# A change to a kernel

A Trainium2 kernel in raw Bass. Each change is traced through the code before it is run; then its result is given, and at the end why.

## The inputs

From the reference program:

~~~python
kernel_name = 'mk_hybrid_d2_jaxref_r4_2a8d07'
~~~

The reference program's inputs, by name, type and shape:

~~~text
L0_attn_a_x: float32 [2, 2048, 256]
L0_attn_a_W_in: float32 [256, 512]
L0_attn_a_W_xproj: float32 [256, 128]
L0_attn_a_W_dt: float32 [64, 256]
L0_attn_a_b_dt: float32 [256]
L0_attn_a_W_out: float32 [256, 256]
L0_attn_a_b_out: float32 [256]
L0_attn_a_W_res: float32 [256, 32]
L0_attn_a_A_log: float32 [16]
L0_attn_b_attn_W: float32 [256, 512]
L0_attn_b_attn_b: float32 [512]
L0_attn_b_freq_W: float32 [512, 64]
L0_attn_b_freq_b: float32 [64]
L0_attn_b_out_W: float32 [128, 256]
L0_attn_b_out_b: float32 [256]
L0_attn_b_proj_W: float32 [256, 256]
L0_attn_b_proj_b: float32 [256]
L0_attn_b_identity: float32 [256]
L0_ffn_slot_init: float32 [64, 256]
L0_ffn_w1: float32 [512, 128]
L0_ffn_b1: float32 [128]
L0_ffn_w2: float32 [128, 64]
L0_ffn_b2: float32 [64]
L0_ffn_tau: float32 [1]
L0_ffn_Wih: float32 [768, 256]
L0_ffn_Whh: float32 [768, 256]
L0_ffn_bih: float32 [768]
L0_ffn_bhh: float32 [768]
L0_ffn_wq: float32 [256, 64]
L0_ffn_bq: float32 [64]
L0_ffn_wk: float32 [256, 64]
L0_ffn_bk: float32 [64]
L0_ffn_wv: float32 [256, 256]
L0_ffn_bv: float32 [256]
L0_ffn_ln_g: float32 [256]
L0_ffn_ln_b: float32 [256]
L0_ffn_wvp: float32 [256, 256]
L0_ffn_bvp: float32 [256]
L0_ffn_wo: float32 [256, 256]
L0_ffn_bo: float32 [256]
L1_attn_a_W_in: float32 [1024, 256]
L1_attn_a_conv_w: float32 [512, 4]
L1_attn_a_conv_b: float32 [512]
L1_attn_a_k_ssm: float32 [512, 1024]
L1_attn_a_D_skip: float32 [512]
L1_attn_a_W_out: float32 [256, 512]
L1_attn_b_Wq: float32 [256, 256]
L1_attn_b_Wk: float32 [256, 256]
L1_attn_b_Wv: float32 [256, 256]
L1_attn_b_Wo: float32 [256, 256]
L1_ffn_W1: float32 [1024, 256]
L1_ffn_b1: float32 [1024]
L1_ffn_W2: float32 [256, 1024]
L1_ffn_b2: float32 [256]
~~~

## The kernel

This version passes the check below. Parts that the changes do not touch are left out, as marked.

~~~python
import numpy as np
from contextlib import ExitStack
import concourse.bass as bass
from concourse import mybir
F32 = mybir.dt.float32
I32 = mybir.dt.int32
ACT = mybir.ActivationFunctionType
ALU = mybir.AluOpType
AX = mybir.AxisListType
P = 128
B, T, D = 2, 2048, 256
NT = B * T // P
TB = T // P
KD = D // P
# ... lines 15 to 27 left out
    def sb(self, name, shape, dt=F32):
        return self.stack.enter_context(self.nc.sbuf_tensor(f"{self.name}_{name}", shape, dt))
    def ps(self, name, shape):
        return self.stack.enter_context(self.nc.psum_tensor(f"{self.name}_{name}", shape, F32))
# ... lines 32 to 34 left out
def load_phase(nc, env):
    ins = env["ins"]
    with Phase(nc, "load") as ph:
        loaded = ph.sem("loaded")
        filled = ph.sem("filled")
        with nc.Block() as block:
# ... lines 41 to 46 left out
            def _(pool):
                nc.gpsimd.memset(env["ones"][:, :], 1.0).then_inc(filled, 1)
# ... lines 49 to 59 left out
def layernorm_phase(nc, env, name, natural=None, measured=False, early=None):
# ... lines 61 to 73 left out
        loaded = ph.sem("loaded")
# ... lines 75 to 79 left out
            def _(sp):
                if early is not None:
                    loads = early(sp, loaded)
                    sp.wait_ge(loaded, 16 * loads)
            @block.vector
            def _(dve):
                def moments(q):
                    if not measured:
                        for t in quarter(q):
                            nc.vector.bn_stats(stats[:, t, :], x[:, t, :]).then_inc(stats_done, 1)
                    for t in quarter(q):
                        if not measured:
                            dve.wait_ge(stats_done, t + 1)
                        nc.vector.bn_aggr(mv[:, t, :], stats[:, t, :]).then_inc(mv_done, 1)
                def normalized(q):
                    tiles = slice(q * QT, (q + 1) * QT)
                    dve.wait_ge(rstd_done, q + 1)
                    nc.vector.scalar_tensor_tensor(shift[:, tiles], mv[:, tiles, 0], -1.0, rstd[:, tiles], ALU.mult, ALU.mult).then_inc(shift_done, 1)
                    for t in quarter(q)[0::2]:
                        nc.vector.tensor_scalar(xn[:, t, :], x[:, t, :], mv[:, t, 0:1], rstd[:, t:t + 1], ALU.subtract, ALU.mult).then_inc(xn_vector, 1)
                moments(0)
                moments(1)
                for q in range(QUARTERS):
                    normalized(q)
                    if q + 2 < QUARTERS:
                        moments(q + 2)
            @block.scalar
            def _(act):
                nc.scalar.preload_act_table_set(EXP_LN)
                def roots(q):
                    tiles = slice(q * QT, (q + 1) * QT)
                    act.wait_ge(mv_done, (q + 1) * QT)
                    nc.scalar.activation(lnv[:, tiles], mv[:, tiles, 1], ACT.Ln, bias=env["ln_eps"][:, 0:1]).then_inc(ln_done, 1)
                    act.wait_ge(ln_done, q + 1)
                    nc.scalar.activation(rstd[:, tiles], lnv[:, tiles], ACT.Exp, scale=-0.5).then_inc(rstd_done, 1)
                def normalized(q):
                    act.wait_ge(shift_done, q + 1)
                    for t in quarter(q)[1::2]:
                        nc.scalar.activation(xn[:, t, :], x[:, t, :], ACT.Identity, scale=rstd[:, t:t + 1], bias=shift[:, t:t + 1]).then_inc(xn_scalar, 1)
                def turned(g):
                    act.wait_ge(tp_done, g + 1)
                    for k in range(KD):
                        last = nc.scalar.activation(xnT[:, k, g * (G * P):(g + 1) * (G * P)], tp[g % 2][k][:, :], ACT.Copy)
                    last.then_inc(tp_free, 1)
                roots(0)
                for q in range(QUARTERS):
                    if q + 1 < QUARTERS:
                        roots(q + 1)
                    normalized(q)
                    for g in range(max(q - 1, 0) * PER_Q, q * PER_Q):
                        turned(g)
                for g in range((QUARTERS - 1) * PER_Q, GROUPS):
                    turned(g)
            @block.tensor
            def _(pe):
                for g in range(GROUPS):
                    if g >= 2:
                        pe.wait_ge(tp_free, g - 1)
                    pe.wait_ge(xn_vector, (g + 1) * (G // 2))
                    pe.wait_ge(xn_scalar, (g + 1) * (G // 2))
                    for k in range(KD):
                        for t in range(g * G, (g + 1) * G):
                            last = nc.tensor.transpose(tp[g % 2][k][:, (t % G) * P:(t % G + 1) * P], xn[:, t, k * P:(k + 1) * P], env["ident"][:, :])
                    last.then_inc(tp_done, 1)
N, R = 16, 64
E = 4
J = D // E
CS = 32
PAD = 2 * CS
EPS_PHASE = 1e-10
EPS_MAG = 1e-8
LN2 = float(np.log(2.0))
H_START = 0.01
def scan_inputs_phase(nc, env):
    ins, xnT, table, gate = env["ins"], env["xnT"], env["table"], env["gate"]
    TURNS = TB
    DH = P
    TU = T // 4
    with Phase(nc, "prep") as ph:
        w_in = ph.sb("w_in", [P, KD, 2 * D])
# ... lines 160 to 172 stand in the diff
        poly = [ph.sb(f"poly{k}", [P, B * D]) for k in range(6)]
        small = ph.sb("small", [P, B * D])
        dts = ph.sb("dts", [P, B, E, 2, J])
        xr0 = ph.sb("xr0", [P, TU])
# ... lines 177 to 183 stand in the diff
        p_t1 = ph.ps("p_t1", [P, 4, P])
        loaded, rep_done, zeroed, pad_done = ph.sem("loaded"), ph.sem("rep_done"), ph.sem("zeroed"), ph.sem("pad_done")
        xt_done, in_done, xz_done = ph.sem("xt_done"), ph.sem("in_done"), ph.sem("xz_done")
        silu_done, gate_done = ph.sem("silu_done"), ph.sem("gate_done")
        r_done, r_copied, dt_done = ph.sem("r_done"), ph.sem("r_copied"), ph.sem("dt_done")
        abs_done, exp_done, log_done = ph.sem("abs_done"), ph.sem("exp_done"), ph.sem("log_done")
        poly_done, soft_done, dts_done = ph.sem("poly_done"), ph.sem("soft_done"), ph.sem("dts_done")
        tab_done, tab_copied, stored = ph.sem("tab_done"), ph.sem("tab_copied"), ph.sem("stored")
        unit_done, root_done, merged = ph.sem("unit_done"), ph.sem("root_done"), ph.sem("merged")
        scratch = env["scratch"]
        with nc.Block() as block:
            @block.sync
            def _(sp):
# ... lines 197 to 204 stand in the diff
                sp.wait_ge(pad_done, 16 * B)
                sp.sem_inc(stored, 16)
                with sp.Fori(0, TURNS) as i:
                    sp.wait_ge(dts_done, i + 3)
                    for b in range(B):
                        sp.dma_start(scratch[b, bass.ds(i * P, P), :], dts[:, b, :, :, :]).then_inc(stored, 16)
                sp.wait_ge(stored, TURNS * 16 * B + 16)
            @block.gpsimd
# ... lines 213 to 218 stand in the diff
                        for q, src in ((c, w_xp[:, k, R + c:R + 2 * N:2]), (2 + c, w_res[:, k, c:2 * N:2]),
                                       (4 + c, w_xp[:, k, R + 2 * N + c:R + 4 * N:2])):
                            nc.gpsimd.tensor_copy(w_rep[:, k, q, :, :], src.unsqueeze(2).to_broadcast([P, N, E])).then_inc(rep_done, 1)
                with pool.Fori(0, TURNS) as i:
                    pool.wait_ge(xz_done, i * B + 1)
                    for b in range(B):
                        nc.gpsimd.tensor_copy(xt[:, b, :, :], xnT[:, :, bass.ds(i * P + b * T, P)]).then_inc(xt_done, 1)
# ... lines 226 to 270 stand in the diff
                        i = pair * 2 + s
                        nc.scalar.preload_act_table_set(SILU)
# ... lines 273 to 284 stand in the diff
                        nc.scalar.activation(table[:, bass.ds(i * P, P), 4:6].rearrange("p t q -> p q t"), p_t1[:, 0:2, :], ACT.Copy).then_inc(tab_copied, 1)
                        act.wait_ge(dt_done, i + 1)
                        nc.scalar.activation(absx[:, :], p_dt[:, :], ACT.Abs).then_inc(abs_done, 1)
                        act.wait_ge(abs_done, i + 1)
                        act.wait_ge(dts_done, i + 2)
                        nc.scalar.activation(e[:, :], absx[:, :], ACT.Exp, scale=-1.0).then_inc(exp_done, 1)
                        act.wait_ge(exp_done, i + 1)
                        nc.scalar.activation(big[:, :], e[:, :], ACT.Ln, bias=env["ones"][:, 0:1]).then_inc(log_done, 1)
                for u in range(T // TU):
                    act.wait_ge(unit_done, 4 * u + 4)
                    nc.scalar.activation(xrs[:, :], xsq[:, :], ACT.Ln, scale=2.0 ** 40).then_inc(root_done, 1)
                    act.wait_ge(root_done, 2 * u + 1)
                    nc.scalar.activation(xrs[:, :], xrs[:, :], ACT.Exp, scale=-0.5, bias=env["unit_bias"][:, 0:1]).then_inc(root_done, 1)
            @block.vector
            def _(dve):
                dve.sem_inc(dts_done, 2)
                with dve.Fori(0, TURNS // 2) as pair:
                    for s in range(2):
                        i = pair * 2 + s
                        dve.wait_ge(exp_done, i + 1)
                        nc.vector.tensor_scalar(poly[0][:, :], e[:, :], -0.25, 1.0 / 3.0, ALU.mult, ALU.add).then_inc(poly_done, 1)
                        dve.wait_ge(poly_done, i * 8 + 1)
                        nc.vector.scalar_tensor_tensor(poly[1][:, :], poly[0][:, :], -1.0, e[:, :], ALU.mult, ALU.mult).then_inc(poly_done, 1)
                        dve.wait_ge(poly_done, i * 8 + 2)
                        nc.vector.scalar_tensor_tensor(poly[2][:, :], poly[1][:, :], 0.5, e[:, :], ALU.add, ALU.mult).then_inc(poly_done, 1)
                        dve.wait_ge(poly_done, i * 8 + 3)
                        nc.vector.tensor_scalar(poly[3][:, :], poly[2][:, :], -1.0, 1.0, ALU.mult, ALU.add).then_inc(poly_done, 1)
                        nc.vector.tensor_scalar(small[:, :], e[:, :], 0.02, None, ALU.is_lt).then_inc(poly_done, 1)
                        dve.wait_ge(poly_done, i * 8 + 5)
                        nc.vector.tensor_tensor(poly[4][:, :], poly[3][:, :], e[:, :], ALU.mult).then_inc(poly_done, 1)
                        dve.wait_ge(poly_done, i * 8 + 6)
                        dve.wait_ge(log_done, i + 1)
                        dve.sem_inc(merged, 1)
                        nc.vector.copy_predicated(big[:, :], small[:, :].bitcast(I32), poly[4][:, :]).then_inc(poly_done, 1)
                        dve.wait_ge(poly_done, i * 8 + 7)
                        dve.wait_ge(stored, i * (16 * B) + 16)
                        nc.vector.scalar_tensor_tensor(
# ... lines 322 to 328 stand in the diff
                dve.wait_ge(tab_copied, 2 * TURNS + 2)
                for u in range(T // TU):
                    xr = [table[:, u * TU:(u + 1) * TU, 2 + c] for c in range(2)]
                    if u:
                        dve.wait_ge(soft_done, 2 * u)
                    nc.vector.tensor_scalar(xr0[:, :], xr[0], EPS_PHASE, None, ALU.add).then_inc(unit_done, 1)
                    nc.vector.tensor_tensor(xsq[:, :], xr[1], xr[1], ALU.mult).then_inc(unit_done, 1)
                    dve.wait_ge(unit_done, 4 * u + 2)
                    nc.vector.tensor_tensor(xrs[:, :], xr0[:, :], xr0[:, :], ALU.mult).then_inc(unit_done, 1)
                    dve.wait_ge(unit_done, 4 * u + 3)
                    nc.vector.tensor_tensor(xsq[:, :], xsq[:, :], xrs[:, :], ALU.add).then_inc(unit_done, 1)
                    dve.wait_ge(root_done, 2 * u + 2)
                    nc.vector.tensor_tensor(xr[0], xr0[:, :], xrs[:, :], ALU.mult).then_inc(soft_done, 1)
                    nc.vector.tensor_tensor(xr[1], xr[1], xrs[:, :], ALU.mult).then_inc(soft_done, 1)
DVE_STEP = ["c0", "c1", "w0", "w1", "sq0", "sq1", "r2", "n2", "bx0", "bx1", "uw0", "uw1", "h0", "h1", "nh", "hp", "dot", "dl", "F", "s", "V"]
ACT_STEP = ["al", "l", "M", "ln2", "E", "rsq", "L1", "R", "th2", "l2", "mag", "lnh", "nsq", "lm", "lnn", "ru", "rs", "cm"]
PE_STEP = ["carrier", "y"]
STEPS = {"dve": (DVE_STEP, "h0"), "act": (ACT_STEP, "l2"), "pe": (PE_STEP, "carrier")}
def scan_phase(nc, env):
    ins, table, gate, gated = env["ins"], env["table"], env["gate"], env["xnT"]
    scratch = env["scratch"]
    NCH, CHUNKS = T // CS, 8
    YS, MASKS = CS // 4, 8
    TAB_STEP = 2
    SHIFT = 2.0 ** 10
    FINAL = {who: CS * len(order) for who, (order, _) in STEPS.items()}
    CLEARS = len(STEPS)
    LEAVERS = len(STEPS)
    with Phase(nc, "scan") as ph:
        step_in = ph.sb("step_in", [P, 2, CS, 2, J])
        tab = ph.sb("tab", [P, 2, CS, 6])
        c_masked = ph.sb("c_masked", [P, 2, CS, 2, 8])
        y_mask = ph.sb("y_mask", [P, 8])
        mean_mat = ph.sb("mean_mat", [P, 32])
        eps_row = ph.sb("eps_row", [1, 3])
        h_start = ph.sb("h_start", [P, 2])
        a_neg, a_log, a_pos = ph.sb("a_neg", [P, 1]), ph.sb("a_log", [P, 1]), ph.sb("a_pos", [P, 1])
        alpha = ph.sb("alpha", [P, 2, J])
        hb = ph.sb("hb", [P, 2, 3, J])
        c, w, sq, uw, bx, V = (ph.sb(n, [P, 2, J]) for n in ("c", "w", "sq", "uw", "bx", "V"))
        r2, n2, rsq, R, th2, nh, lm, dl, mag, ru, F, cm = (
            ph.sb(n, [P, J]) for n in ("r2", "n2", "rsq", "R", "th2", "nh", "lm", "dl", "mag", "ru", "F", "cm"))
        act_ps = [ph.ps(f"act_ps{k}", [P, 512]) for k in range(2)]
        lr, E2, ln2 = (act_ps[0][:, q * J:(q + 1) * J] for q in range(3))
        M, L1, l2, lnh = (act_ps[1][:, q * J:(q + 1) * J] for q in range(4))
        hs, products = ph.sb("hs", [P, 2]), ph.sb("products", [P, 2])
        squares, nsq, lnn = act_ps[1][:, 256:259], act_ps[1][:, 260:261], act_ps[0][:, 260:261]
        dot, s_, rs = (ph.sb(n, [P, 1]) for n in ("dot", "s", "rs"))
        p_car = [ph.ps(f"p_car{k}", [P, 512]) for k in range(2)]
        p_y = [ph.ps(f"p_y{k}", [P, 512]) for k in range(2)]
        const, start, a_ready, h_ready = ph.sem("const"), ph.sem("start"), ph.sem("a_ready"), ph.sem("h_ready")
        dma_in = [ph.sem(f"dma_in{k}") for k in range(2)]
        tab_in, mask_in, bx_first, al_first = ph.sem("tab_in"), ph.sem("mask_in"), ph.sem("bx_first"), ph.sem("al_first")
        y_out, left, cleared, taken = ph.sem("y_out"), ph.sem("left"), ph.sem("cleared"), ph.sem("taken")
        counts = [{who: ph.sem(f"{who}_steps{par}") for who in STEPS} for par in range(2)]
        DMAS = B * E
        def after(engine, who, name, par, k):
            if k < 0:
                par, k = 1 - par, CS - 1
            engine.wait_ge(counts[par][who], k * len(STEPS[who][0]) + STEPS[who][0].index(name) + 1)
        def before_step_0(engine, who):
            order, first = STEPS[who]
            engine.sem_inc(counts[1][who], FINAL[who] - (len(order) - order.index(first)))
        def leave(engine, k):
            if k == 1:
                engine.sem_inc(left, 1)
        def following(par, k):
            return (par, k + 1) if k < CS - 1 else (1 - par, 0)
        with nc.Block() as block:
            @block.sync
            def _(sp):
                sp.dma_start(y_mask[:, :], ins["c_y_mask"]).then_inc(const, 16)
                sp.dma_start(mean_mat[:, :], ins["c_mean"]).then_inc(const, 16)
                sp.dma_start(h_start[:, :], ins["c_h_start"]).then_inc(const, 16)
                a_src = ins["L0_attn_a_A_log"].unsqueeze(1).to_broadcast([N, E])
                for b in range(B):
                    sp.dma_start(a_log[b * N * E:(b + 1) * N * E, :], a_src).then_inc(const, 16)
                def load(par, t0):
                    for b in range(B):
                        for e in range(E):
                            src = scratch[b, bass.ds(t0, CS), e * 2 * J:(e + 1) * 2 * J].unsqueeze(0).to_broadcast([N, CS, 2 * J])
                            dst = step_in[b * N * E + e:(b + 1) * N * E:E, par, :, :, :].rearrange("p t f j -> p t (f j)")
                            sp.dma_start(dst, src).then_inc(dma_in[par], 16)
                load(0, 0)
                sp.sem_inc(cleared, CLEARS)
                with sp.Fori(0, NCH // CHUNKS) as i:
                    for q in range(CHUNKS):
# ... lines 416 to 419 left out
                        sp.sem_inc(taken, 1)
# ... lines 421 to 430 left out
            def _(pe):
# ... lines 432 to 438 left out
                def epsilon(slot, start=True):
                    nc.tensor.matmul(p_car[slot][:, 0:3], env["ones"][0:1, :], eps_row[:, :], start=start, stop=not start)
# ... lines 441 to 445 left out
                pe.sem_inc(counts[1]["pe"], 1)
                epsilon(0)
                with pe.Fori(0, NCH // CHUNKS) as i:
                    for q in range(CHUNKS):
# ... lines 450 to 452 left out
                        pe.sem_inc(taken, 1)
# ... lines 454 to 467 left out
            def _(act):
# ... lines 469 to 475 left out
                def op(par, dst, src, func, **kw):
                    nc.scalar.activation(dst, src, func, **kw).then_inc(counts[par]["act"], 1)
# ... lines 478 to 496 left out
                def copy_table(par, t0):
                    nc.scalar.activation(tab[:, par, :, :], table[:, bass.ds(t0, CS), :], ACT.Copy).then_inc(tab_in, 1)
# ... lines 499 to 509 left out
                with act.Fori(0, NCH // CHUNKS) as i:
                    for q in range(CHUNKS):
                        par, n = q % 2, i * CHUNKS + q
                        act.wait_ge(cleared, (n + 1) * CLEARS)
                        act.sem_inc(taken, 1)
                        for k in range(CS):
# ... lines 516 to 533 left out
                            after(act, "act", "E", par, k)
                            op(par, L1[:, :], E2[:, :], ACT.Ln, bias=1.0)
                            after(act, "act", "L1", par, k)
                            op(par, R[:, :], L1[:, :], ACT.Exp, scale=-1.0)
                            after(act, "act", "R", par, k)
                            op(par, th2[:, :], R[:, :], ACT.Square, scale=2.0, bias=-1.0)
# ... lines 540 to 542 left out
            def _(dve):
# ... lines 544 to 570 left out
                def output(par, t0, k):
                    t, cols = k + 1 - YS, slice(4 * (k + 1 - YS), 4 * (k + 1))
                    after(dve, "pe", "y", par, k)
                    nc.vector.tensor_tensor(
                        gated[:, :, :].rearrange("p h (b t) -> p (h b) t", b=B)[:, :, bass.ds(t0 + t, YS)],
                        p_y[par][:, cols].rearrange("p (t m) -> p m t", m=4),
                        gate[:, :, :, :].rearrange("p h b t -> p (h b) t")[:, :, bass.ds(t0 + t, YS)], ALU.mult).then_inc(y_out, 1)
# ... lines 578 to 591 left out
                with dve.Fori(0, NCH // CHUNKS) as i:
                    for q in range(CHUNKS):
# ... lines 594 to 596 left out
                        dve.sem_inc(taken, 1)
                        for k in range(CS):
# ... lines 599 to 614 left out
                            if k == CS - 1:
                                dve.wait_ge(dma_in[nxt], (i * (CHUNKS // 2) + (q + 1) // 2 + 1) * (DMAS * 16))
                                dve.wait_ge(tab_in, n + 2)
                                dve.sem_inc(taken, 1)
# ... lines 619 to 624 left out
                            after(dve, "act", "R", par, k)
                            for comp in range(2):
                                after(dve, "dve", f"uw{comp}", par, k)
                                stt(sem, hb[:, slot, 2 - comp, :], R[:, :], 0.5, uw[:, comp, :], ALU.subtract, ALU.mult, accum_out=hs[:, comp:comp + 1])
# ... lines 629 to 632 left out
    ins, x, gated, stats = env["ins"], env["x"], env["xnT"], env["ln_stats"]
# ... lines 634 to 638 left out
        loaded, biased, o_done, added, measured = (ph.sem(n) for n in ("loaded", "biased", "o_done", "added", "measured"))
# ... lines 640 to 674 left out
def recurrence_layer(nc, env):
    layernorm_phase(nc, env, "ln_a")
    with Phase(nc, "rec") as ph:
        env["table"] = ph.sb("table", [P, T + PAD, 6])
        env["gate"] = ph.sb("gate", [P, 2, B, T])
# ... lines 680 to 683 left out
DQ, DH = D // 4, D // 2
# ... lines 685 to 702 left out
def route_phase(nc, env, name):
    ins, xnT, xn, alphaT = env["ins"], env["xnT"], env["xn"], env["alphaT"]
    G = 4
    GROUPS_R = NT // G
    with Phase(nc, name) as ph:
# ... lines 708 to 711 left out
        bias1 = ph.sb("bias1", [DH, 1])
        hT = ph.sb("hT", [DH, 2, G * P])
# ... lines 714 to 731 left out
        with nc.Block() as block:
# ... lines 733 to 739 left out
            def _(pe):
# ... lines 741 to 757 left out
                for g in range(GROUPS_R):
# ... lines 759 to 761 left out
                    nc.tensor.matmul(p_l[g % 2][:, 0:G * SLOTS], env["ones"][0:1, :], b2[:, :, :], start=True, stop=False)
# ... lines 763 to 767 left out
                for g in range(GROUPS_R):
# ... lines 769 to 777 left out
                    for t in tiles(g):
                        nc.tensor.matmul(p_s[b][0:SLOTS, 0:D], alpha[:, t, :], xn[:, t, :], start=False, stop=False)
                        nc.tensor.matmul(p_s[b][0:SLOTS, D:D + 1], alpha[:, t, :], env["ones"][:, 0:1], start=False, stop=False)
# ... lines 781 to 844 left out
def slot_phase(nc, env, name):
    ins, slots, sums, values = env["ins"], env["slots"], env["slot_sums"], env["slot_values"]
    W = {"wihT": ("c_WihT", 3 * D), "whhT": ("c_WhhT", 3 * D), "wq": ("L0_ffn_wq", DQ), "wk": ("L0_ffn_wk", DQ),
         "wv": ("L0_ffn_wv", D), "wvp": ("L0_ffn_wvp", D), "wo": ("L0_ffn_wo", D)}
    with Phase(nc, name) as ph:
# ... lines 850 to 865 left out
        loaded, done, sub = ph.sem("loaded"), ph.sem("done"), ph.sem("sub")
# ... lines 867 to 869 left out
        with nc.Block() as block:
# ... lines 871 to 885 left out
            def _(pe):
                pe.wait_ge(loaded, 16 * DMAS)
                def transposes(name, dst, src, n=KD):
                    chain.before(pe, name)
                    for k in range(n):
                        last = nc.tensor.transpose(dst[:, k * P:(k + 1) * P], src[:, k * P:(k + 1) * P], env["ident"][:, :])
                    last.then_inc(done, 1)
                def product(dst, lhsT, rhs, bias=None, first=True, last=True):
                    for k in range(KD):
                        m = nc.tensor.matmul(dst, lhsT(k), rhs(k), start=(first and k == 0), stop=(last and bias is None and k == KD - 1))
                    if bias is not None:
                        m = nc.tensor.matmul(dst, env["ones"][0:1, :], bias, start=False, stop=last)
# ... lines 898 to 977 left out
    ins, x, alphaT, values, stats = env["ins"], env["x"], env["alphaT"], env["slot_values"], env["ln_stats"]
# ... lines 979 to 981 left out
        loaded, o_done, added, measured = (ph.sem(n) for n in ("loaded", "o_done", "added", "measured"))
# ... lines 983 to 1010 left out
def slot_layer(name, measured):
    def phase(nc, env):
        with Phase(nc, name) as ph:
# ... lines 1014 to 1017 left out
            with Phase(nc, name + "_in") as ph_in:
# ... lines 1019 to 1021 left out
                w1, w2 = ph_in.sb("w1", [P, 2 * KD, DH]), ph_in.sb("w2", [DH, SLOTS])
                b1, b2, tau = ph_in.sb("b1", [DH, 1]), ph_in.sb("b2", [1, G, SLOTS]), ph_in.sb("tau", [P, 1])
# ... lines 1024 to 1044 left out
GT = 512
# ... lines 1046 to 1050 left out
def mix_start_phase(nc, env):
    ins, xnT, parts, mix, mix_bias = env["ins"], env["xnT"], env["parts"], env["mix"], env["mix_bias"]
    with Phase(nc, "mix0") as ph:
# ... lines 1054 to 1065 left out
        with nc.Block() as block:
# ... lines 1067 to 1075 left out
            def _(pe):
# ... lines 1077 to 1090 left out
                pe.sem_inc(f_done, 1)
                with pe.Fori(0, NG // 2) as i:
                    for s in range(2):
                        n = i * 2 + s
                        pe.wait_ge(q_copied, n * KD + KD)
                        for h in range(KD):
                            for k in range(KD):
                                last = nc.tensor.matmul(p_q[s][h][:, :], w_q[:, k, h * P:(h + 1) * P], xnT[:, k, bass.ds(n * GT, GT)],
# ... lines 1099 to 1106 left out
            def _(act):
# ... lines 1108 to 1114 left out
                act.sem_inc(q_copied, 2 * KD)
                act.sem_inc(f_copied, 2)
                for b in range(B):
                    with act.Fori(0, NG // B // 2) as i:
                        for s in range(2):
# ... lines 1120 to 1125 left out
                            act.sem_inc(taken, 1)
                            nc.scalar.activation(parts[:, 0, b, bass.ds((i * 2 + s) * GT + LEAD, GT)], p_f[s][:, :], ACT.Copy).then_inc(f_copied, 1)
def mix_levels_phase(nc, env):
    ins, parts, mix, mix_bias, q_out = env["ins"], env["parts"], env["mix"], env["mix_bias"], env["q_out"]
    GP = GT // P
# ... lines 1131 to 1143 left out
        loaded, bias_done = ph.sem("loaded"), ph.sem("bias_done")
# ... lines 1145 to 1282 left out
    ins, x, xnT, q_out, stats = env["ins"], env["x"], env["xnT"], env["q_out"], env["ln_stats"]
# ... lines 1284 to 1293 left out
        loaded, biased, v_done, v_copied, q_done, y_done, o_done, added, measured = (
            ph.sem(n) for n in ("loaded", "biased", "v_done", "v_copied", "q_done", "y_done", "o_done", "added", "measured"))
# ... lines 1296 to 1411 left out
def ternary_phase(nc, env, name):
    ins, x, xnT = env["ins"], env["x"], env["xnT"]
    GP = GT // P
    with Phase(nc, name) as ph:
# ... lines 1416 to 1434 left out
        with nc.Block() as block:
            @block.tensor
            def _(pe):
                chain.before(pe, "total")
                nc.tensor.matmul(p_h[0][:, 0:2], env["ones"][:, :], sums[:, :], start=True, stop=True).then_inc(first, 1)
                chain.after(pe, "q0")
                for n in range(NG):
# ... lines 1442 to 1451 left out
                    for g in range(GP):
                        if n:
                            pe.wait_ge(added, (n - 1) * GP + g + 1)
                        nc.tensor.matmul(p_o[g][:, 0:D], env["ones"][0:1, :], b2[:, :], start=True, stop=False)
# ... lines 1456 to 1563 left out
CH = 2 * D
# ... lines 1565 to 1567 left out
NB = 256
# ... lines 1569 to 1574 left out
CU = CT // 2
CW = CU * P
def long_filter_phase(nc, env):
    ins, spectra, forward = env["ins"], env["filter_spectra"], env["forward"]
    with Phase(nc, "filter") as ph:
# ... lines 1580 to 1584 left out
        with nc.Block() as block:
# ... lines 1586 to 1606 left out
            def _(dve):
                nc.vector.tensor_tensor(taps[0:1, 0, :], taps[0:1, 0, :], skip[:, :], ALU.add).then_inc(skip_added, 1)
                for l in range(LAGS):
                    dve.wait_ge(k_copied, 4 * min(l + 1, KB))
                    for mt in range(2):
                        for c in range(2):
                            minus = (mt + c) % 2 == 0
                            dst, shifted = (turned if c else spectra[:, :, :, 0, :])[:, l, mt, :], k_spec[:, max(l - 1, 0), mt, 1 - c, :]
                            if l == 0:
                                nc.vector.tensor_copy(dst, k_spec[:, l, mt, c, :]).then_inc(summed, 1)
                            elif l == KB:
                                nc.vector.tensor_scalar(dst, shifted, -1.0 if minus else 1.0, None, ALU.mult).then_inc(summed, 1)
                            else:
                                nc.vector.tensor_tensor(dst, k_spec[:, l, mt, c, :], shifted, ALU.subtract if minus else ALU.add).then_inc(summed, 1)
# ... lines 1621 to 1623 left out
def convolution_phase(nc, env):
    ins, x, xnT = env["ins"], env["x"], env["xnT"]
# ... lines 1626 to 1629 left out
    with Phase(nc, "conv") as ph:
        w_in = ph.sb("w_in", [P, KD, 2 * CH])
# ... lines 1632 to 1640 left out
        gate = ph.sb("gate", [P, CU, NB])
# ... lines 1642 to 1644 left out
        loaded, zeroed = ph.sem("loaded"), ph.sem("zeroed")
# ... lines 1646 to 1649 left out
        g_done, gate_done, i_done, y_done, o_done, added = (ph.sem(n) for n in ("g_done", "gate_done", "i_done", "y_done", "o_done", "added"))
# ... lines 1651 to 1659 left out
        with nc.Block() as block:
            @block.sync
            def _(sp):
                sp.dma_start(w_in[:, :, :], k_tiles(ins["c_conv_W_inT"])).then_inc(loaded, 16)
# ... lines 1664 to 1668 left out
            def _(pool):
                nc.gpsimd.memset(zeros[:, :, :], 0.0).then_inc(zeroed, 1)
            @block.tensor
            def _(pe):
                pe.wait_ge(loaded, 16 * DMAS)
                def project(n, first, dst):
                    h, b, i = place(n)
                    for ct in range(CU):
                        ch = first + h * CW + ct * P
                        for k in range(KD):
                            last = nc.tensor.matmul(dst[:, ct, :], w_in[:, k, ch:ch + P], xnT[:, k, b * T + i * NB:b * T + (i + 1) * NB],
                                                    start=(k == 0), stop=(k == KD - 1))
                    return last
                for n in range(-2, UNITS + 1):
                    if inside(n - 1):
# ... lines 1684 to 1692 left out
                        if n - 1:
                            pe.wait_ge(gate_done, n - 1)
# ... lines 1695 to 1716 left out
                    if inside(n - 1):
# ... lines 1718 to 1721 left out
                        for t in range(BT):
                            for k in range(CU):
                                last = nc.tensor.matmul(p_o[:, t, :], gate[:, k, t * P:(t + 1) * P], w_out[:, h * CU + k, :], start=(k == 0), stop=(k == CU - 1))
                        last.then_inc(o_done, 1)
            @block.scalar
            def _(act):
                nc.scalar.preload_act_table_set(SILU)
                act.wait_ge(loaded, 16 * DMAS)
                act.wait_ge(zeroed, 1)
                for n in range(-2, UNITS + 1):
                    if inside(n + 1):
                        act.wait_ge(filtered, (n + 2) * (CU * HALO))
                        nc.scalar.activation(u[:, :, :], u[:, :, :], ACT.Silu).then_inc(u_done, 1)
                    if inside(n - 1):
# ... lines 1736 to 1738 left out
                        nc.scalar.activation(gate[:, :, :], p_g[:, :, :], ACT.Silu).then_inc(gate_done, 1)
# ... lines 1740 to 1771 left out
            def _(dve):
                dve.wait_ge(loaded, 16 * DMAS)
                def gated(n):
                    dve.wait_ge(i_done, n + 1)
                    dve.wait_ge(gate_done, n + 1)
                    nc.vector.tensor_tensor(gate[:, :, :], p_i[:, :, :], gate[:, :, :], ALU.mult).then_inc(y_done, 1)
# ... lines 1778 to 1842 left out
HEADS, HD = 16, 16
THETA = 10000.0
PARTS = 3
HG = 4
GROUPS = B * HEADS // HG
TERMS = [(0, 0), (0, 1), (0, 2), (1, 0), (1, 1), (2, 0)]
ROWS = len(TERMS) * HD
VW = 32
BF16 = mybir.dt.bfloat16
def attention_inputs_phase(nc, env):
    ins, xnT, v, scratch = env["ins"], env["xnT"], env["v"], env["qk_scratch"]
# ... lines 1854 to 1856 left out
    with Phase(nc, "qkv") as ph:
# ... lines 1858 to 1871 left out
        with nc.Block() as block:
            @block.sync
            def _(sp):
                for m in range(M):
                    g, b, i, u = place(m)
                    sp.wait_ge(low_done, m + 1)
                    dst = scratch[u // 2, b, :, u % 2 * P:(u % 2 + 1) * P, i * GT:(i + 1) * GT].rearrange("r p t -> p r t")
                    sp.dma_start(dst, parts[:, m % SLOTS_P, :, :]).then_inc(stored[m % SLOTS_P], 16)
# ... lines 1880 to 1957 left out
def attention_phase(nc, env):
    ins, v, out, scratch = env["ins"], env["v"], env["attended"], env["qk_scratch"]
    CHUNKS = T // GT
    GP = GT // P
# ... lines 1962 to 1987 left out
    for it in range(GROUPS):
# ... lines 1989 to 2002 left out
    with Phase(nc, "attn") as ph:
# ... lines 2004 to 2018 left out
        ps = ph.ps("ps", [P, 8, GT])
        loaded, filled, masked, ones_done, cast = (ph.sem(n) for n in ("loaded", "filled", "masked", "ones_done", "cast"))
# ... lines 2021 to 2027 left out
        with nc.Block() as block:
            @block.sync
            def _(sp):
                def load(it, h):
                    k, b, first = slot(it, h), it // (GROUPS // B), (it % (GROUPS // B) * HG + h) * HD
                    for w, dst in enumerate((qT, kT)):
                        for n, term in enumerate(TERMS):
                            src = scratch[w, b:b + 1, term[w], first:first + HD, :].rearrange("o d t -> d o t")
                            sp.dma_start(dst[n * HD:(n + 1) * HD, k:k + 1, :], src).then_inc(qk_in[k], 16)
                def move_rows(it):
                    sp.wait_ge(top_copied, it + 1)
                    for r in range(PARTS):
                        for h0, h1 in row_runs(it):
                            dst = qT[ROWS + r:ROWS + r + 1, slot(it, h0):slot(it, h0) + h1 - h0, :].rearrange("o h t -> o (h t)")
                            sp.dma_start(dst, top_rows[h0 * TB:h1 * TB, r, :]).then_inc(top_in, 16)
# ... lines 2043 to 2079 left out
            def _(pe):
# ... lines 2081 to 2112 left out
                def scores(it, n, pair):
# ... lines 2114 to 2117 left out
                    for h in (2 * pair, 2 * pair + 1):
                        dst = ps[:, h, :]
                        k = kT[:, slot(it, h), kt * P:(kt + 1) * P]
                        q = qT[:, slot(it, h), c * GT + off:(c + 1) * GT]
                        last = nc.tensor.matmul(dst[:, off:], k, q, start=True, stop=kt < GP * c)
                        if kt >= GP * c:
                            last = nc.tensor.matmul(dst[:, off:off + P], ident[:, :], mask[:, 1, :], start=False, stop=True)
# ... lines 2125 to 2172 left out
            def _(act):
# ... lines 2174 to 2177 left out
                nc.scalar.activation(kT[ROWS:ROWS + PARTS, :, :], env["ones"][ROWS:ROWS + PARTS, 0:1].unsqueeze(2).to_broadcast([PARTS, SLOTS_QK, T]), ACT.Copy).then_inc(ones_done, 1)
# ... lines 2179 to 2204 left out
            def _(dve):
# ... lines 2206 to 2236 left out
                def divide(chunk):
# ... lines 2238 to 2245 left out
                    dst = out[:, b * TB + c * GP:b * TB + (c + 1) * GP, hg * (HG * HD):(hg + 1) * (HG * HD)].rearrange("p g (h d) -> p g h d", d=HD)
                    nc.vector.tensor_tensor(dst, turned[:, :, :, 0:HD], inv[:, :, :].unsqueeze(3).to_broadcast([P, GP, HG, HD]), ALU.mult).then_inc(top_read, 1)
# ... lines 2248 to 2262 left out
    ins, x, y, stats = env["ins"], env["x"], env["attended"], env["ln_stats"]
# ... lines 2264 to 2269 left out
        loaded, t_done, yt_done, o_done, added, measured = (ph.sem(n) for n in ("loaded", "t_done", "yt_done", "o_done", "added", "measured"))
# ... lines 2271 to 2340 left out
def host_layout(**inputs):
# ... lines 2342 to 2344 left out
    b, n, e = p // (N * E), p // E % N, p % E
    m = np.arange(8)
    arrays["c_y_mask"] = ((e[:, None] % 2 == m // 4) & (e[:, None] // 2 == m // 2 % 2) & (b[:, None] == m % 2)).astype(np.float32)
    arrays["c_mean"] = ((p[:, None] % 32) // E == np.arange(32) // E).astype(np.float32) / np.float32(D)
    phase = np.linspace(0.0, 2.0 * np.pi * (1.0 - 1.0 / N), N)[n]
# ... lines 2350 to 2380 left out
def program(nc, env):
    with ExitStack() as stack:
        for name, shape in (("x", [P, NT, D]), ("xnT", [P, KD, NT * P]), ("ident", [P, P]),
                            ("ln_stats", [P, NT, 6]), ("ln_eps", [P, 1]), ("ones", [P, P]), ("unit_bias", [P, 1])):
            env[name] = stack.enter_context(nc.sbuf_tensor(name, shape, F32))
        env["scratch"] = nc.dram_tensor("scan_scratch", (B, T + PAD, 2 * D), F32, kind="Internal").ap()
# ... lines 2387 to 2396 left out
    ins = {name: nc.dram_tensor(name, a.shape, mybir.dt.from_np(a.dtype), kind="ExternalInput").ap() for name, a in arrays.items()}
# ... lines 2398 to 2400 left out
~~~

## The check

Each version is built for the chip and then run in the instruction-level simulator with its race detector on. The run must end, and the outputs must be finite and agree with the reference within bounds. A version can fail by a data race, a semaphore race, a deadlock, NaN or inf, wrong values, a read of memory that it has not written, or a refusal by the build. The simulator fills memory that was never written with NaN and refuses most reads of bytes that still belong to an earlier tile.

## Change 1, to the kernel above

~~~diff
--- before.py
+++ after.py
@@ -160,13 +160,12 @@
         w_xp = ph.sb("w_xp", [P, KD, R + 4 * N])
         w_res = ph.sb("w_res", [P, KD, 2 * N])
         w_rep = ph.sb("w_rep", [P, KD, 6, N, E])
-        w_dt = ph.sb("w_dt", [R, D])
-        b_dt = ph.sb("b_dt", [1, D])
+        w_dt = ph.sb("w_dt", [R + 1, D])
         zero = ph.sb("zero", [PAD, 2 * D])
         xt = ph.sb("xt", [P, B, KD, P])
         xin = ph.sb("xin", [P, 2, B, D])
-        xz = ph.sb("xz", [P, B, 4, P])
-        rT = ph.sb("rT", [R, B, P])
+        xz = ph.sb("xz", [P, KD, B, P])
+        rT = ph.sb("rT", [R + 1, B, P])
         absx = ph.sb("absx", [P, B * D])
         e = ph.sb("e", [P, B * D])
         big = ph.sb("big", [P, B * D])
@@ -177,7 +176,7 @@
         xsq = ph.sb("xsq", [P, TU])
         xrs = ph.sb("xrs", [P, TU])
         p_in = ph.ps("p_in", [P, B, D])
-        p_xz = [ph.ps(f"p_xz{b}", [P, 4, P]) for b in range(B)]
+        p_xz = [ph.ps(f"p_xz{h}", [P, 2, B, P]) for h in range(2)]
         p_r = ph.ps("p_r", [P, 4, P])
         p_dt = ph.ps("p_dt", [P, B * D])
         p_t0 = ph.ps("p_t0", [P, 4, P])
@@ -197,8 +196,8 @@
                 sp.dma_start(w_in[:, :, :], ins["L0_attn_a_W_in"].rearrange("(k p) e -> p k e", p=P)).then_inc(loaded, 16)
                 sp.dma_start(w_xp[:, :, :], ins["L0_attn_a_W_xproj"].rearrange("(k p) e -> p k e", p=P)).then_inc(loaded, 16)
                 sp.dma_start(w_res[:, :, :], ins["L0_attn_a_W_res"].rearrange("(k p) e -> p k e", p=P)).then_inc(loaded, 16)
-                sp.dma_start(w_dt[:, :], ins["L0_attn_a_W_dt"]).then_inc(loaded, 16)
-                sp.dma_start(b_dt[:, :], ins["L0_attn_a_b_dt"].rearrange("(o e) -> o e", o=1)).then_inc(loaded, 16)
+                sp.dma_start(w_dt[0:R, :], ins["L0_attn_a_W_dt"]).then_inc(loaded, 16)
+                sp.dma_start(w_dt[R:R + 1, :], ins["L0_attn_a_b_dt"].rearrange("(o e) -> o e", o=1)).then_inc(loaded, 16)
                 sp.wait_ge(zeroed, 2)
                 for b in range(B):
                     sp.dma_start(scratch[b, T:T + PAD, :], zero[:, :]).then_inc(pad_done, 16)
@@ -213,6 +212,9 @@
             def _(pool):
                 nc.gpsimd.memset(table[:, T:T + PAD, :], 0.0).then_inc(zeroed, 1)
                 nc.gpsimd.memset(zero[:, :], 0.0).then_inc(zeroed, 1)
+                pool.wait_ge(zeroed, 2)
+                nc.gpsimd.memset(rT[R:R + 1, :, :], 1.0).then_inc(rep_done, 1)
+                pool.wait_ge(rep_done, 1)
                 pool.wait_ge(loaded, 16 * 5)
                 for k in range(KD):
                     for c in range(2):
@@ -226,45 +228,43 @@
             @block.tensor
             def _(pe):
                 pe.wait_ge(loaded, 16 * 5)
-                pe.wait_ge(rep_done, KD * 6)
+                pe.wait_ge(rep_done, KD * 6 + 1)
                 pe.sem_inc(xz_done, 1)
                 with pe.Fori(0, TURNS) as i:
-                    pe.wait_ge(silu_done, (i + 1) * 3)
-                    pe.wait_ge(gate_done, (i + 1) * B)
+                    pe.wait_ge(silu_done, (i + 1) * 2)
+                    pe.wait_ge(gate_done, i + 1)
                     for b in range(B):
                         pe.wait_ge(xt_done, i * B + b + 1)
                         for k in range(KD):
                             last = nc.tensor.matmul(p_in[:, b, :], xt[:, b, k, :], w_in[:, k, 0:D], start=(k == 0), stop=(k == KD - 1))
                     last.then_inc(in_done, 1)
-                    for b in range(B):
-                        for h in range(4):
-                            for k in range(KD):
-                                last = nc.tensor.matmul(p_xz[b][:, h, :], w_in[:, k, h * DH:(h + 1) * DH], xt[:, b, k, :],
-                                                        start=(k == 0), stop=(k == KD - 1))
-                        last.then_inc(xz_done, 1)
-                    for b in range(B):
-                        pe.wait_ge(silu_done, (i + 1) * 3 + b + 2)
+                    for h in range(4):
                         for k in range(KD):
-                            last = nc.tensor.matmul(p_r[0:R, b, :], w_xp[:, k, 0:R], xz[:, b, k, :], start=(k == 0), stop=(k == KD - 1))
+                            last = nc.tensor.matmul(p_xz[h // 2][:, h % 2, :, :], w_in[:, k, h * DH:(h + 1) * DH], xt[:, :, k, :],
+                                                    start=(k == 0), stop=(k == KD - 1))
+                        if h % 2:
+                            last.then_inc(xz_done, 1)
+                    pe.wait_ge(silu_done, (i + 1) * 2 + 2)
+                    for k in range(KD):
+                        last = nc.tensor.matmul(p_r[0:R, 0:B, :], w_xp[:, k, 0:R], xz[:, k, :, :], start=(k == 0), stop=(k == KD - 1))
                     last.then_inc(r_done, 1)
                     pe.wait_ge(tab_copied, i * 2 + 2)
-                    for b in range(B):
-                        for q in range(6):
-                            dst = (p_t0[b * N * E:(b + 1) * N * E, q, :] if q < 4 else p_t1[b * N * E:(b + 1) * N * E, q - 4, :])
-                            for k in range(KD):
-                                last = nc.tensor.matmul(dst, w_rep[:, k, q, :, :].rearrange("p n e -> p (n e)"), xz[:, b, k, :],
+                    for q in range(6):
+                        for k in range(KD):
+                            for b in range(B):
+                                dst = (p_t0[b * N * E:(b + 1) * N * E, q, :] if q < 4 else p_t1[b * N * E:(b + 1) * N * E, q - 4, :])
+                                last = nc.tensor.matmul(dst, w_rep[:, k, q, :, :].rearrange("p n e -> p (n e)"), xz[:, k, b, :],
                                                         start=(k == 0), stop=(k == KD - 1))
                     last.then_inc(tab_done, 1)
                     pe.wait_ge(r_copied, i + 1)
                     pe.wait_ge(dts_done, i + 2)
                     for b in range(B):
-                        nc.tensor.matmul(p_dt[:, b * D:(b + 1) * D], rT[:, b, :], w_dt[:, :], start=True, stop=False)
-                        last = nc.tensor.matmul(p_dt[:, b * D:(b + 1) * D], env["ones"][0:1, :], b_dt[:, :], start=False, stop=True)
+                        last = nc.tensor.matmul(p_dt[:, b * D:(b + 1) * D], rT[:, b, :], w_dt[:, :], start=True, stop=True)
                     last.then_inc(dt_done, 1)
             @block.scalar
             def _(act):
-                act.sem_inc(silu_done, 3)
-                act.sem_inc(gate_done, B)
+                act.sem_inc(silu_done, 2)
+                act.sem_inc(gate_done, 1)
                 act.sem_inc(tab_copied, 2)
                 with act.Fori(0, TURNS // 2) as pair:
                     for s in range(2):
@@ -273,12 +273,12 @@
                         act.wait_ge(dts_done, i + 1)
                         act.wait_ge(in_done, i + 1)
                         nc.scalar.activation(xin[:, s, :, :], p_in[:, :, :], ACT.Silu).then_inc(silu_done, 1)
-                        for b in range(B):
-                            act.wait_ge(xz_done, i * B + b + 2)
-                            nc.scalar.activation(xz[:, b, 0:2, :], p_xz[b][:, 0:2, :], ACT.Silu).then_inc(silu_done, 1)
-                            nc.scalar.activation(gate[:, :, b, bass.ds(i * P, P)], p_xz[b][:, 2:4, :], ACT.Silu).then_inc(gate_done, 1)
+                        act.wait_ge(xz_done, i * 2 + 2)
+                        nc.scalar.activation(xz[:, :, :, :], p_xz[0][:, :, :, :], ACT.Silu).then_inc(silu_done, 1)
+                        act.wait_ge(xz_done, i * 2 + 3)
+                        nc.scalar.activation(gate[:, :, :, bass.ds(i * P, P)], p_xz[1][:, :, :, :], ACT.Silu).then_inc(gate_done, 1)
                         act.wait_ge(r_done, i + 1)
-                        nc.scalar.activation(rT[:, :, :], p_r[0:R, 0:B, :], ACT.Copy).then_inc(r_copied, 1)
+                        nc.scalar.activation(rT[0:R, :, :], p_r[0:R, 0:B, :], ACT.Copy).then_inc(r_copied, 1)
                         nc.scalar.preload_act_table_set(EXP_LN)
                         act.wait_ge(tab_done, i + 1)
                         nc.scalar.activation(table[:, bass.ds(i * P, P), 0:4].rearrange("p t q -> p q t"), p_t0[:, :, :], ACT.Copy).then_inc(tab_copied, 1)
@@ -322,7 +322,7 @@
                             dts[:, :, :, 0, :].rearrange("p b e j -> p (b e) j"), p_dt[:, :].rearrange("p (f j) -> p f j", j=J), 0.0,
                             big[:, :].rearrange("p (f j) -> p f j", j=J), ALU.max, ALU.add).then_inc(poly_done, 1)
                         dve.wait_ge(poly_done, i * 8 + 8)
-                        dve.wait_ge(silu_done, (i + 1) * 3 + 1)
+                        dve.wait_ge(silu_done, (i + 1) * 2 + 1)
                         nc.vector.tensor_tensor(
                             dts[:, :, :, 1, :].rearrange("p b e j -> p (b e) j"), dts[:, :, :, 0, :].rearrange("p b e j -> p (b e) j"),
                             xin[:, s, :, :].rearrange("p b (e j) -> p (b e) j", j=J), ALU.mult).then_inc(dts_done, 1)
~~~

### Trace

1. Hunks in order.
   - Tiles: `w_dt` grows to `[R + 1, D]` and `b_dt` goes. `xz` becomes `[P, KD, B, P]` and `rT` becomes `[R + 1, B, P]`.
   - PSUM: `p_xz` is indexed by half `h`, each `[P, 2, B, P]`.
   - Sync: the bias loads into `w_dt[R:R + 1, :]`, on `loaded`.
   - Pool: a wait on `zeroed`, a memset of `rT[R:R + 1]` on `rep_done`, and a wait on it.
   - Tensor: new counts for `rep_done`, `silu_done`, `gate_done`; the projections take both batches at once; the table loop becomes q, k, b; one matmul per batch in `p_dt`.
   - Scalar: seeds 2 and 1; one Silu for `xz`, one for `gate`; copy into `rT[0:R]`.
   - Vector: the `silu_done` threshold.

2. Setup counts. The sync queue still issues five loads (`w_in`, `w_xp`, `w_res`, two parts of `w_dt`), so `16 * 5` = 80 is the full total. Rows 0..63 and row 64 of `w_dt` are disjoint and both precede the tensor wait on 80. No printed line still names `b_dt`.

3. Who writes row 64 of `rT`? `memset(rT[R:R + 1, :, :], 1.0)` with R = 64 starts at partition 64, in SBUF, on an engine that may write there. It brings `rep_done` to 1. The copies add KD * 2 * 3 = 12, giving 13, and the tensor engine waits for `KD * 6 + 1` = 13. Can the pool wait for 1 be met by something else? All the copies stand behind that wait in the pool queue, so only the memset can meet it. The wait on `zeroed` at 2 uses the two memsets in front of it, and sync's wait on 2 is unaffected. The scalar copy later touches only rows 0..63, so the ones row survives all 16 trips.

4. `silu_done`. The seed is 2, and each trip adds one for `xin` and one for `xz`. At trip i the start value is 2 + 2i.
   - Tensor start: `(i + 1) * 2` is 2, 16 and 32 at i = 0, 7, 15, meaning the previous trip's `xin` and `xz` are done.
   - Vector: `(i + 1) * 2 + 1` is 3, 17, 33, meaning this trip's `xin` is done.
   - Tensor before `p_r`: `(i + 1) * 2 + 2` is 4, 18, 34, meaning `xz` is done.

   All increments come from one engine whose queue is strict FIFO, so the counts cannot swap meaning.

5. `gate_done` has seed 1 and one increment a trip. The tensor wait `i + 1` is 1, 8, 16: the previous trip's read of `p_xz[1]` is complete before its overwrite. `p_xz[0]` and `p_in` are covered by step 4.

6. `xz_done` has seed 1 and two increments a trip, after h = 1 and h = 3. Scalar waits for `i * 2 + 2` (2, 16, 32) for half 0 and `i * 2 + 3` (3, 17, 33) for half 1. Pool waits for `i * B + 1` = 1, 15, 31, which is the end of the previous trip's h = 3, hence after every read of `xt`; the `p_in` reads come earlier in the same queue. The Trainium skill (TensorE: Matmul & The Clock Gate) states that matmuls complete in program order, so the increment covers the earlier ones.

7. Do scalar reads of half 0 collide with tensor writes of half 1? Each `p_xz` tile is 2 * 2 * 128 * 4 = 2048 bytes, one whole bank. While scalar reads `p_xz[0]`, the tensor engine writes `p_xz[1]`, another bank. Within one tile, h = 1 starts after h = 0 has accumulated both k, so the clearing of bits by its first matmul leaves finished data alone. The seven PSUM tiles occupy seven banks, as before.

8. Shapes and meaning. `xt[:, :, k, :]` gives [128, 2, 128], 256 moving columns, matching `p_xz[h // 2][:, h % 2, :, :]`. Channel blocks 0 and 1 land in `p_xz[0]`, so `xz[:, k, b, :]` is channel block k of batch b, as the new reads expect. Blocks 2 and 3 land in `p_xz[1]` in order (h, b, t), and `gate[:, :, :, bass.ds(i * P, P)]` has the same order, with three free dims of sizes 2, 2, 128. `p_r[0:R, 0:B, :]` takes 256 columns, half a bank, from `xz[:, k, :, :]`.

9. Is `xz` overwritten while still read? In trip i scalar writes it after `xz_done` 2i + 2, behind all table matmuls of trip i - 1 on the tensor queue; scalar had also waited for `tab_done`. `rT` of trip i - 1 is read by the `p_dt` matmuls, and scalar waited for `dt_done` in that trip before writing `rT` again. `p_r` is rewritten only after the tensor engine itself waited for `r_copied`. All three close.

10. The table loop now interleaves two open accumulation groups: for each q, k = 0 on b = 0, k = 0 on b = 1, then k = 1 on both. Does the second start erase the first partial sum? N * E = 64, so b = 0 writes partitions 0..63 and b = 1 writes 64..127. The Trainium skill (PSUM — Partial Sum Buffer) says a first matmul clears bits over the bank times the 32-partition quadrants it writes, and that groups in different quadrants of one bank are independent. Batch 0 owns quadrants 0 and 1, batch 1 quadrants 2 and 3. So b = 0's k = 1 finds its bits set and adds. The next q clears bits only of finished columns. These are column tiles with the same full row span, not different row tiles, so the row-tile collision rule does not apply.

11. `p_dt`. `rT[:, b, :]` is [65, 128] and `w_dt[:, :]` is [65, 256]; both start at partition 0. The product adds 1.0 times the bias row, the former second matmul's value. The two batches use columns 0..255 and 256..511 of one bank. Each is a single starting matmul, so batch 1 clearing bits cannot damage batch 0's data. The waits on `r_copied` and `dts_done` remain; row 64 is ordered by step 3.

12. Deadlock check, trip 0: tensor waits 2 and 1, both seeded; pool waits 1, seeded, and copies. Tensor runs `p_in` and all four h without a scalar wait. Scalar then does `xin`, `xz` and `gate`; tensor passes 4, makes `p_r`; scalar copies, tensor fills the tables (`tab_copied` seeded 2) and then `p_dt`. No wait points backward. `dts_done` at i + 1 before `xin` is unchanged and protects slot i % 2 last used at i - 2.

13. Weighing: no fault was found. The riskiest change is the interleaved table accumulation, closed by `p_t0[b * N * E:(b + 1) * N * E, q, :]` placing the batches in separate quadrants. Next is the ones row of `rT`, closed by `pe.wait_ge(rep_done, KD * 6 + 1)`. The forecast is that the version passes; what remains is how strictly the simulator treats two open groups in one bank.

Verdict before the run: it passes the check (chance of passing: 90 in 100).

### Result

The version passed the check. It also gave the right result on a Trainium2 chip.

## Why change 1 passed

A near version failed with a data race:

~~~text
RaceCondition: Serialization hazard (Pool instruction with Q7 core 4 writing SBUF partitions 64-79 then Pool instruction with Q7 core 0 writing SBUF partitions 64-79): the earlier instruction is Pool instruction #8 and engine Pool is only synchronized with Pool instructions through #7 when the current instruction issues; two Q7 cores both reading, or both writing, the same 16 SBUF partitions at the same time can corrupt data and hang the Pool engine (seen on trn2 hardware). Make the Pool engine wait for the earlier instruction's completion before it issues the current one.
Earlier instruction:
[cut]
~~~

From that version to this one:

~~~diff
--- before.py
+++ after.py
@@ -213,5 +213,7 @@
                 nc.gpsimd.memset(table[:, T:T + PAD, :], 0.0).then_inc(zeroed, 1)
                 nc.gpsimd.memset(zero[:, :], 0.0).then_inc(zeroed, 1)
+                pool.wait_ge(zeroed, 2)
                 nc.gpsimd.memset(rT[R:R + 1, :, :], 1.0).then_inc(rep_done, 1)
+                pool.wait_ge(rep_done, 1)
                 pool.wait_ge(loaded, 16 * 5)
                 for k in range(KD):
~~~

The riskiest place is `nc.gpsimd.memset(rT[R:R + 1, :, :], 1.0)`. With R = 64 it is the one printed Pool operand of this phase that starts at partition 64. Q7 cores count from the operand's start, so core 0 serves partitions 64-79 there. In an operand starting at partition 0, core 4 serves them.

The near version's message reports core 4 writing 64-79, then core 0 writing 64-79, with Pool synchronized only through #7. It does not name the pair. In the printed Pool code of this phase only the `rT` memset puts core 0 on 64-79, so it is the later one; of the memsets before it only that of `table[:, T:T + PAD, :]`, which spans 128 partitions, puts core 4 there. The memset of `zero` covers only 64 partitions, cores 0 to 3.

`pool.wait_ge(zeroed, 2)` counts both earlier memsets, so the `rT` memset issues after they complete. `pool.wait_ge(rep_done, 1)` closes the mirror pair, core 0 then core 4, against the first `w_rep` copy; that pair alone was not run.

The deciding rule, two cores on the same 16 partitions, comes from the message. The Trainium skill (GPSIMD Engine Reference) adds that consecutive Pool instructions are no barrier between cores. Before the change the printed Pool operands of this phase all started at partition 0, so each group kept its core.

The trace in hindsight. Steps 4 to 6 and 8 to 11 carry the pass: counts, layout, and the quadrant argument for the interleaved groups. Step 3 recounts correctly (12 copies plus the memset make 13) but treats the two Pool waits only as counts. It never asks which Q7 core serves partition 64, so the hazard they close went unseen. Step 13 credits the ones row to `pe.wait_ge(rep_done, KD * 6 + 1)`, which orders the tensor engine and not Pool against itself. The simulator pass and the correct chip result settle the stated doubt about two open groups in one bank for this kernel. No step rested on a left-out line.

To carry over. When a change adds a Pool instruction whose operand starts at a nonzero partition, work out which core serves each 16 partitions there and in the neighbouring Pool instructions, and look for a Pool wait on completion on both sides where the cores differ.
